# A change to a kernel

A Trainium2 kernel in raw Bass. Each change is traced through the code before it is run; then its result is given, and at the end why.

## The inputs

The reference program's inputs, by name, type and shape:

~~~text
x: float32 [64, 64, 1024]
itok_B_8_3872: int32 [64]
itok_B_0_7: int32 [64]
itok_B_0_2: int32 [64]
condB_codebook: float32 [64]
L0_cond_log_dt: float32 [64]
L0_cond_C: float32 [64, 64, 2]
L0_cond_log_A_real: float32 [64, 64]
L0_cond_A_imag: float32 [64, 64]
L0_cond_D: float32 [64]
L1_cond_W: float32 [1024, 1024]
L1_cond_Wr: float32 [8, 1024]
L1_cond_A: float32 [8, 16, 1024]
L1_cond_B: float32 [8, 1024, 16]
L2_cond_W: float32 [1024, 1024]
L2_cond_lora_A: float32 [5, 1024, 32]
L2_cond_lora_B_w: float32 [1024, 32]
L3_cond_weight: float32 [1024, 1024]
L3_cond_scale_log: float32 [1024, 8, 1]
L3_cond_lora_A: float32 [64, 1024]
L3_cond_lora_B: float32 [1024, 64]
~~~

## The kernel

This version passes the check below. Parts that the changes do not touch are left out, as marked.

~~~python
from contextlib import ExitStack
import math
import concourse.bass as bass
from concourse import mybir
F32 = mybir.dt.float32
F32R = mybir.dt.float32r
I32 = mybir.dt.int32
U32 = mybir.dt.uint32
U8 = mybir.dt.uint8
ALU = mybir.AluOpType
ACT = mybir.ActivationFunctionType
AX_X = mybir.AxisListType.X
P = 128
# ... lines 14 to 18 left out
def resid_stack_kernel(nc, x, lengths, languages, labels, codebook, log_dt, C_ri, log_A_real, A_imag, D_skip,
                       W1, Wr, A_lang, B_lang, W2, A_lab, B_lab, W3, scale_log, A3_lora, B3_lora, out):
    B, H, L = x.shape
    N = A_imag.shape[1]
    NC = L // P
    E, R, _ = A_lang.shape
    ER = E * R
    NL, _, RL = A_lab.shape
    LR = NL * RL
    R3 = A3_lora.shape[0]
    K_CODES = codebook.shape[0]
    HB = 2
    TILES = H // HB
    SPAN = 32
    LOWC = ER + E + LR
    C_H, C_LOG, C_LOW = L, L + ER, L + ER + E
    MW = L + LOWC
    EW = L + ER
    KP = 2 * P
    PARTS = P // SPAN
    MULT = SPAN + 2 * PARTS + 2
# ... lines 40 to 45 stand in the diff
        off = cursor[0] if at is None else at
        size = 4 * math.prod(shape[1:])
        t = nc.alloc_sbuf_tensor_at(name, shape, dt, offset=off)
        cursor[0] = off + (size + 31) // 32 * 32
        return t
    QUARTERS = 4
    QO = L // QUARTERS
    QT_TILES = QO // P
    QCOLS = QT_TILES * L
    FIXED = 4
    ident = place("ident", [P, P], F32)
    iota = place("iota", [P, K_CODES], F32)
    mask = place("mask", [P, NC, B], I32)
    langbias = place("langbias", [P, E], F32)
    labsel = place("labsel", [P, NL], F32)
    region_m = cursor[0]
    Mh = place("Mh", [P, NC, MW], F32R)
    Ml = place("Ml", [P, NC, MW], F32R)
    R1h = place("R1h", [P, L], F32R)
    R1l = place("R1l", [P, L], F32R)
    R2s = place("R2s", [3 * RL, L], F32R)
# ... lines 67 to 80 left out
    A3 = [place("A3a", [P, NC, QO], F32)]
    region_q = cursor[0]
    vq = place("vq", [P, QT_TILES, L], F32)
    dq = [place(f"dq{n}", [P, QT_TILES, L], F32) for n in range(2)]
    step_t = place("step_t", [P, 2, 1024], F32)
    qq = [place(f"quant{q}", [P, QT_TILES, L], F32) for q in range(QUARTERS)]
# ... lines 87 to 109 left out
    A3.append(place("A3b", [P, NC, QO], F32, at=region_lowrank))
    m32 = place("m32", [P, 2, QO], F32)
    assert cursor[0] <= after_lowrank
    over = [nc.alloc_sbuf_tensor_at(f"above{n}", [P, FIXED, QCOLS], U8, offset=at)
             for n, at in enumerate((region_q - 4 * NC * QO, region_q + 4 * (3 * QCOLS + 2 * 1024)))]
    scale8 = place("scale8", [NC, P * NC], F32, at=region_q + 4 * (4 * QCOLS + 2 * 1024))
    B3n = place("B3n", [R3, L], F32, at=region_q + 4 * (5 * QCOLS + 2 * 1024))
    B3T = place("B3T", [R3, L], F32)
    A3raw = place("A3raw", [R3, L], F32, at=region_q + 4 * (6 * QCOLS + 2 * 1024))
# ... lines 119 to 129 left out
    assert cursor[0] <= region_q + 4 * (5 * QCOLS + 2 * 1024)
    assert cursor[0] <= region_q + 4 * (5 * QCOLS + 2 * 1024)
# ... lines 132 to 167 left out
    at_quant2, at_quant3 = (region_q + 4 * (n * QCOLS + 2 * 1024) for n in (5, 6))
# ... lines 169 to 178 left out
    assert cursor[0] <= at_quant3 + 4 * QCOLS
# ... lines 180 to 198 left out
    assert cursor[0] <= region_lowrank + 4 * NC * QO, (cursor[0], region_lowrank)
    with ExitStack() as ctx:
        bank = [ctx.enter_context(nc.psum_tensor(f"bank{n}", [P, BANK], F32)) for n in range(8)]
        def sem(name):
            return ctx.enter_context(nc.semaphore(name))
        ld_kgen, ld_codes, ld_ids, ld_d = sem("ld_kgen"), sem("ld_codes"), sem("ld_ids"), sem("ld_d")
        ld_b3, ld_a3, ld_rank, ld_alang, a_turned, ld_blang, ld_la = sem("ld_b3"), sem("ld_a3"), sem("ld_rank"), sem("ld_alang"), sem("a_turned"), sem("ld_blang"), sem("ld_la")
        ld_w1, ld_scale = [sem(f"ld_w1_block{it}") for it in range(NC)], sem("ld_scale")
        ld_c = sem("ld_c")
        ld_w2, ld_w3 = [sem("ld_w2a"), sem("ld_w2b")], [sem(f"ld_w3_tile{t}") for t in range(QT_TILES)]
        kpad_stored = sem("kpad_stored")
        ident_ready, consts_ready, pool_step, bw_ready, e1_ready, a2_ready = (
            sem("ident_ready"), sem("consts_ready"), sem("pool_step"), sem("bw_ready"), sem("e1_ready"), sem("a2_ready"))
        dve_step, act_step, stage_full, stage_free = sem("dve_step"), sem("act_step"), sem("stage_full"), sem("stage_free")
        places_ready, sel_ready, early_done = sem("places_ready"), sem("sel_ready"), sem("early_done")
        nat_rem, nat_sin, nat4_ready = sem("nat_rem"), sem("nat_sin"), sem("nat4_ready")
        tab_rem, tab_sin, tab_pow, tab_moved, tab_out = sem("tab_rem"), sem("tab_sin"), sem("tab_pow"), sem("tab_moved"), sem("tab_out")
        exp_ready, exp_done, cols_ready, a3_pad = sem("exp_ready"), sem("exp_done"), sem("cols_ready"), sem("a3_pad")
        kern_full = sem("kern_full")
        kf_ready, kh_ready, kl_ready = sem("kf_ready"), sem("kh_ready"), sem("kl_ready")
        b3t_full, b3_hi, b3_lo, qt_main, qt_taken = sem("b3t_full"), sem("b3_hi"), sem("b3_lo"), sem("qt_main"), sem("qt_taken")
# ... lines 220 to 225 stand in the diff
            eng.sem_inc(passed[name], 1)
        W2_BY_PE = 2
        def deltas(q):
            return [("delta", q, n) for n in range(2 * QT_TILES)]
        def first_two(*its):
            return [("qt0", kt, it) for it in its for kt in range(2)]
        def stagings(q):
            return [("a3", q, (q + k) % QUARTERS) for k in range(QUARTERS)]
        order = [("w2t", 0, 0), ("w2t", 0, 1), ("scale",), ("qt0", 0, 0), ("w2t", 1, 0), ("w2t", 1, 1), ("qt0", 0, 1), ("qt0", 1, 0),
                 ("qt0", 1, 1), ("codesT",)] + first_two(2, 3) + [("codes",)] + first_two(4)
        order += deltas(0) + first_two(5, 6, 7)
        between = {2: deltas(1)[:2], 3: deltas(1)[2:], 5: [("nat4",)] + deltas(2)[:2], 6: deltas(2)[2:]}
        for kt in range(2, NC):
            order += [("qt", kt, 0), ("qt", kt, 1)]
            if kt == 2:
                order += [("wrt",), ("qt", 0, 3), ("qt", 1, 3)]
# ... lines 242 to 255 stand in the diff
        mno = {j: n for n, j in enumerate(j for j in order if j[0] == "m")}
        LAST_Q = QUARTERS - 1
        M_LAST = mno["m", LAST_Q, 0]
        KERN_IN = 4
        def m_bank(n):
            return bank[2 + n % 6 if n < M_LAST else 4 + n % 4]
        def m_before(n):
            return max([k + 1 for k in range(n) if m_bank(k) is m_bank(n)], default=0)
        def stage(j):
            return bank[jobno[j] % 2]
        def m_parts(q, mt):
            cols = slice(q * QO, (q + 1) * QO)
            if mt == MT:
                return slice(0, 3 * RL), R2s[:, cols], None
            if mt == NC:
                return slice(0, P), R1h[:, cols], R1l[:, cols]
            return slice(0, P), Mh[:, mt, cols], Ml[:, mt, cols]
        x_loaded, xt_loaded, out_stored = sem("x_loaded"), sem("xt_loaded"), sem("out_stored")
        toep_loaded = sem("toep_loaded")
        end_taken = sem("end_taken")
        tb_done, tb_stored, bt_loaded = sem("tb_done"), sem("tb_stored"), sem("bt_loaded")
        BY_PE = 3
        X_LOADS = HB * P // SPAN
        def load_x(i, t, loaded):
            for bh in range(HB):
                for k in range(PARTS):
                    nc.sync.dma_start(t[k * SPAN:(k + 1) * SPAN, bh, :, :],
                                      bass.AP(x.tensor, bh * SPAN * H * L + HB * i * L + k * SPAN,
                                              [[H * L, SPAN], [P, HB * NC], [1, SPAN]])).then_inc(loaded, 16)
        def load_toep(i):
            for k in range(PARTS):
                src = bass.AP(kpad.tensor, HB * i * 2 * KP + P - SPAN * k - SPAN + 1, [[1, SPAN], [KP, 2 * HB], [1, P]])
                nc.sync.dma_start(toep[k * SPAN:(k + 1) * SPAN, :, :, :].rearrange("p h t m -> p (h t) m").bitcast(F32),
                                  src).then_inc(toep_loaded, 16)
        xq_done, xT_done, xh_done, xl_done = sem("xq_done"), sem("xT_done"), sem("xh_done"), sem("xl_done")
        qb_step, qc_step, bT_done, bh_done, bl_done = sem("qb_step"), sem("qc_step"), sem("bT_done"), sem("bh_done"), sem("bl_done")
        ch_done, cl_done, z_done, z_out = sem("ch_done"), sem("cl_done"), sem("z_done"), sem("z_out")
        scan_step, sk_done, sh_done, sl_done = sem("scan_step"), sem("sk_done"), sem("sh_done"), sem("sl_done")
        t0_done = sem("t0_done")
        conv_done, x0_done, x0h_done, x0l_done = sem("conv_done"), sem("x0_done"), sem("x0h_done"), sem("x0l_done")
        lr_done, gap_done, gexp_done, hg_done = sem("lr_done"), sem("gap_done"), sem("gexp_done"), sem("hg_done")
        hgT_ready, hgTh_done, hgTl_done = sem("hgT_ready"), sem("hgTh_done"), sem("hgTl_done")
        low_done, low3_done, lowT_ready, lowTh_done, lowTl_done = (
            sem("low_done"), sem("low3_done"), sem("lowT_ready"), sem("lowTh_done"), sem("lowTl_done"))
        out_full, out_taken, gate_step, gate_low = sem("out_full"), sem("out_taken"), sem("gate_step"), sem("gate_low")
# ... lines 301 to 305 left out
        with nc.Block() as block:
            @block.sync
            def _(sp):
                def store(i):
                    for hh in range(HB):
                        sp.dma_start(bass.AP(out.tensor, (HB * i + hh) * L, [[H * L, B], [1, L]]),
# ... lines 312 to 321 left out
                def swap_b(i):
# ... lines 323 to 329 left out
                    for k in range(PARTS):
                        src = bass.AP(turned.tensor, k * SPAN, [[HB * P, SPAN], [P, HB], [SPAN * HB * P, PARTS], [1, SPAN]])
                        sp.dma_start(Bt[k * SPAN:(k + 1) * SPAN, :, :].rearrange("p h (a j) -> p h a j", a=PARTS), src).then_inc(bt_loaded, 16)
                def load_w2(ot):
# ... lines 334 to 336 left out
                    for k in range(PARTS):
                        sp.dma_start(W2s[k * SPAN:(k + 1) * SPAN, ot % 2, :].rearrange("p (c a r) -> p c a r", c=NC, a=PARTS),
                                     bass.AP(W2.tensor, ot * P * L + k * SPAN,
# ... lines 340 to 342 left out
                sp.dma_start(cb[:, :], bass.AP(codebook.tensor, 0, [[0, P], [1, K_CODES]])).then_inc(ld_codes, 16)
# ... lines 344 to 350 left out
                for k in range(R3 // SPAN):
                    sp.dma_start(B3n[k * SPAN:(k + 1) * SPAN, :].rearrange("p (a r) -> p a r", r=SPAN),
                                 bass.AP(B3_lora.tensor, k * SPAN, [[R3, SPAN], [SPAN * R3, L // SPAN], [1, SPAN]])).then_inc(ld_b3, 16)
# ... lines 354 to 356 left out
                for t in range(QT_TILES):
                    load_w3(0, t)
                def next_w2(ot):
                    if ot - 2 < W2_BY_PE:
                        sp.wait_ge(stage_full, jobno[("w2t", ot - 2, 1)] + 1)
# ... lines 362 to 365 left out
                for it in range(NC):
                    sp.dma_start(E1[:, it, L:EW].rearrange("p (e r) -> p e r", e=E),
                                 B_lang[:, it * P:(it + 1) * P, :].rearrange("e o r -> o e r")).then_inc(ld_blang, 16)
                for k in range(PARTS):
                    sp.dma_start(A_nat[k * SPAN:(k + 1) * SPAN, :].rearrange("p (c a r) -> p c a r", c=NC, a=PARTS),
                                 bass.AP(A_lang.tensor, k * SPAN, [[L, SPAN], [P, NC], [SPAN * L, PARTS], [1, SPAN]])).then_inc(ld_alang, 16)
                sp.dma_start(Wr_nat[:, :], Wr).then_inc(ld_rank, 16)
                sp.dma_start(BwIn[:, :, :], B_lab.rearrange("(t p) r -> p t r", p=P)).then_inc(ld_rank, 16)
                next_w2(3)
                next_w2(4)
                sp.wait_ge(consts_ready, 1)
                sp.dma_start(kpad[:, :, 0:P], zpad[:, :, :]).then_inc(kpad_stored, 16)
                for a in range(PARTS):
                    sp.dma_start(Drow[a * SPAN:a * SPAN + 1, :], D_skip.rearrange("(a h) -> a h", a=1)).then_inc(ld_d, 16)
                for it in range(NC):
                    sp.dma_start(LA[:, it, :, :], A_lab[:, it * P:(it + 1) * P, :].rearrange("l i r -> i l r")).then_inc(ld_la, 16)
                def next_w3(q):
                    for t in range(QT_TILES):
                        sp.wait_ge(v_used, QT_TILES * (q - 1) + t + 1)
                        load_w3(q, t)
                next_w2(5)
# ... lines 387 to 394 stand in the diff
                for half in range(2):
                    sp.wait_ge(tab_pow, half + 1)
                    for part in range(2):
                        heads = slice((2 * part + half) * HH // 2, (2 * part + half + 1) * HH // 2)
                        for t in (pow_r, pow_i):
                            sp.dma_start(t[(1 - part) * N:(2 - part) * N, heads, :], t[part * N:(part + 1) * N, heads, :]).then_inc(tab_moved, 16)
                load_q(1)
                load_T(1)
                for part, t, ready in ((0, Kh, kh_ready), (1, Kl, kl_ready)):
                    sp.wait_ge(ready, 1)
                    for a in range(PARTS):
                        sp.dma_start(bass.AP(kpad.tensor, 2 * KP * a + part * KP + P, [[SPAN, PARTS], [2 * KP * PARTS, H // PARTS], [1, SPAN]]),
                                     t[a * SPAN:a * SPAN + PARTS, :].rearrange("p (g r) -> p g r", r=SPAN).bitcast(F32)).then_inc(kpad_stored, 16)
                sp.wait_ge(kpad_stored, 16 + 32 * PARTS)
                load_toep(0)
                load_q(2)
                load_within(1)
                load_within(2)
                for i in range(TILES):
                    if i > 0:
                        sp.wait_ge(out_taken, 2 * i + 1)
# ... lines 416 to 424 left out
                for hh in range(HB):
                    sp.dma_start(bass.AP(out.tensor, (HB * LAST + hh) * L, [[H * L, B], [1, BANK]]),
                                 O[hh * B:(hh + 1) * B, 0:BANK]).then_inc(out_stored, 16)
                sp.wait_ge(end_taken, 1)
                sp.dma_start(bass.AP(out.tensor, HB * LAST * L + BANK, [[H * L, B], [1, BANK]]), O[0:B, BANK:L]).then_inc(out_stored, 16)
                sp.wait_ge(out_stored, 32 * TILES + 32)
            @block.gpsimd
            def _(pool):
                shape = [P, HB, PARTS, SPAN]
                to_B, to_C = slice(PARTS, 2 * PARTS), slice(0, PARTS)
                def expand_b(i, first=False):
# ... lines 436 to 439 left out
                    heads = bass.ds(HB * i, HB)
                    for dst, x, e in ((QB, X1T, pow_r), (Q2, X2T, pow_i)):
                        pool.tensor_tensor(dst[:, :, :, :], x[:, heads, to_B].unsqueeze(3).broadcast_to(shape),
# ... lines 443 to 445 left out
                def expand_c(i, b_before):
# ... lines 447 to 452 left out
                    heads = bass.ds(HB * i, HB)
                    for dst, x, e in ((QC, X1T, pow_r), (Q2, X2T, pow_i)):
                        pool.tensor_tensor(dst[:, :, :, :], x[:, heads, to_C].unsqueeze(3).broadcast_to(shape),
# ... lines 456 to 463 left out
                def step(ins):
                    n_step[0] += 1
                    ins.then_inc(pool_step, 1)
                    pool.wait_ge(pool_step, n_step[0])
                step(pool.memset(ident[:, :], 0.0))
                pool.affine_select(out=ident[:, :], in_=ident[:, :], compare_op=ALU.not_equal, fill=1.0, base=0,
# ... lines 470 to 487 left out
                def e1_diagonal(it):
                    pool.wait_ge(ld_w1[it], 16)
                    d = E1[:, it, it * P:(it + 1) * P]
                    pool.tensor_tensor(d, d, ident[:, :], ALU.add).then_inc(e1_ready, 1)
                def a2_diagonal(it):
                    if it < W2_BY_PE:
                        pool.wait_ge(stage_free, jobno[("w2t", it, it // 4)] + 1)
# ... lines 495 to 497 left out
                    pool.tensor_tensor(d, d, ident[:, :], ALU.add).then_inc(a2_ready, 1)
# ... lines 499 to 555 left out
                step(pool.tensor_tensor(adder[:, block[0]], ident[:, block[0]], ident[:, block[1]], ALU.add))
                step(pool.tensor_tensor(adder[:, block[1]], ident[:, block[2]], ident[:, block[3]], ALU.add))
# ... lines 558 to 562 left out
                for j in order:
                    name, *which = j
                    if j == ("lap", MT - 1):
                        pool.wait_ge(lowrank_hi, 3)
                        pool.tensor_tensor(Ml[:, :, C_H:C_LOW], AT[:, :, :], Mh[:, :, C_H:C_LOW].bitcast(F32), ALU.subtract).then_inc(lowrank_lo, 1)
                        pool.tensor_tensor(Ml[:, :, C_LOW:MW], LAp[:, 0:NC, :], Mh[:, :, C_LOW:MW].bitcast(F32), ALU.subtract).then_inc(lowrank_lo, 1)
                        pool.tensor_tensor(BLl[:, :], LAp[:, NC, :], BLh[:, :].bitcast(F32), ALU.subtract).then_inc(lowrank_lo, 1)
                    elif name == "a3" and which[0] == which[1]:
                        q = which[0]
                        pool.wait_ge(stage_free, jobno[j] + 1)
                        for t in range(QT_TILES):
                            d = A3[q % 2][:, q * QT_TILES + t, t * P:(t + 1) * P]
                            pool.tensor_tensor(d, d, ident[:, :], ALU.add).then_inc(a3_ready, 1)
                    elif name == "m":
                        q, mt = which
                        n = mno[j]
                        pool.wait_ge(m_taken, n + 1)
                        if mt == BW:
                            pool.wait_ge(m_lo, n)
                            pool.sem_inc(m_lo, 1)
                            continue
                        rows, hi, lo = m_parts(q, mt)
                        if mt == MT:
# ... lines 586 to 592 stand in the diff
                        if j == ("m", LAST_Q - 1, MT):
                            pool.wait_ge(cols_ready, 1)
                            expand_b(0, first=True)
                            pool.wait_ge(qb_step, Q_STEPS)
                        elif j == ("m", LAST_Q, 3):
                            pool.wait_ge(tab_out, 1)
                            expand_c(None, Q_STEPS)
                            pool.wait_ge(qc_step, Q_STEPS)
                        elif j == ("m", LAST_Q, 4):
                            expand_b(1)
                            pool.wait_ge(qb_step, 2 * Q_STEPS)
                        elif j == ("m", LAST_Q, 5):
                            c_lo(0)
                            pool.wait_ge(cl_done, 1)
                        elif j == ("m", LAST_Q, 6):
                            expand_b(2)
                            pool.wait_ge(qb_step, 3 * Q_STEPS)
                with pool.Fori(0, LAST - 2) as i:
                    expand_c(i + 1, Q_STEPS * (i + 3))
                    c_lo(i + 1)
                    expand_b(i + 3)
# ... lines 614 to 617 left out
            def _(pe):
                def state_transpose(i, first=False):
# ... lines 620 to 622 left out
                    for hh in range(HB):
                        last = pe.transpose(psZ[0][:, hh * P:(hh + 1) * P], QB[:, hh, :, :].rearrange("p k r -> p (k r)"), ident[:, :])
# ... lines 625 to 671 left out
                def gated_transpose(i):
                    pe.wait_ge(hg_done, i + 1)
                    pe.transpose(psT[:, 0:P], hg[:, :, :].rearrange("p e r -> p (e r)"), ident[:, :]).then_inc(hgT_ready, 1)
# ... lines 675 to 679 left out
                def low_transpose(i):
                    pe.wait_ge(low3_done, i + 1)
                    pe.transpose(psT[0:3 * RL, P:2 * P], low3[:, :, :].rearrange("p n r -> p (n r)"), ident[:, :]).then_inc(lowT_ready, 1)
# ... lines 683 to 729 left out
                for n in range(28):
                    pe.transpose(bank[6][:, 0:P], ident[:, :], ident[:, :])
                def several(j, count, one):
                    if jobno[j] >= 2:
                        pe.wait_ge(stage_free, jobno[j] - 1)
                    for n in range(count):
                        last = one(stage(j), n)
                    last.then_inc(stage_full, 1)
                def scale_t():
                    pe.wait_ge(ld_scale, 16)
                    several(("scale",), NC, lambda ps, g: pe.transpose(ps[:, g * NC:(g + 1) * NC], scale8[:, g::NC], ident[0:NC, 0:NC]))
                def delta(q, n):
# ... lines 742 to 746 left out
                    o = (q * QT_TILES + t) * P
# ... lines 748 to 750 left out
                def w2t(ot, half):
                    if half == 0:
                        pe.wait_ge(ld_w2[ot % 2], 16 * (ot // 2 + 1))
                    several(("w2t", ot, half), 4, lambda ps, n: pe.transpose(
                        ps[:, n * P:(n + 1) * P], W2s[:, ot % 2, (4 * half + n) * P:(4 * half + n + 1) * P], ident[:, :]))
                def codes_t():
                    pe.wait_ge(places_ready, 1)
                    src = (cbw[:, 3, :], tau[:, 0:K_CODES], cb[:, :])
                    several(("codesT",), 3, lambda ps, n: pe.transpose(ps[0:K_CODES, n * P:(n + 1) * P], src[n], ident[:, :]))
# ... lines 760 to 763 left out
                def nat4_t():
                    pe.wait_ge(nat4_ready, 1)
                    several(("nat4",), 4, lambda ps, n: pe.transpose(ps[:, n * H:(n + 1) * H], nat4[:, n, :], ident[0:H, 0:H]))
                def wrt():
                    pe.wait_ge(ld_rank, 32)
                    several(("wrt",), NC, lambda ps, c: pe.transpose(ps[:, c * E:(c + 1) * E], Wr_nat[:, c * P:(c + 1) * P], ident[0:E, 0:E]))
                def qt0(kt, it):
                    if it == 0:
                        pe.wait_ge(a2_ready, kt + 1)
                        pe.wait_ge(stage_free, jobno[("w2t", kt, 1)] + 1)
# ... lines 774 to 779 left out
                def qt(kt, part):
                    if part == 0:
                        pe.wait_ge(a2_ready, kt + 1)
                        if kt < W2_BY_PE:
                            pe.wait_ge(stage_free, jobno[("w2t", kt, 1)] + 1)
# ... lines 785 to 801 left out
                def lap(mt):
                    if mt == 0:
                        pe.wait_ge(ld_la, 16 * NC)
                    several(("lap", mt), NC, lambda ps, it: pe.matmul(
                        ps[:, 0:LR], E1[:, it, mt * P:(mt + 1) * P], LA[:, it, :, :].rearrange("p l r -> p (l r)"),
                        start=(it == 0), stop=(it == NC - 1)))
                def a3(q, n):
                    if n == q:
                        pe.wait_ge(quant_done, q + 1)
                    several(("a3", q, n), 2 * QT_TILES, lambda ps, m: pe.transpose(
                        ps[:, m * P:(m + 1) * P], qq[q][:, m % QT_TILES, (2 * n + m // QT_TILES) * P:(2 * n + m // QT_TILES + 1) * P], ident[:, :]))
                def kern():
                    pe.wait_ge(cols_ready, 3)
                    pe.wait_ge(tab_out, 1)
                    pe.wait_ge(m_taken, M_LAST)
                    for g in range(H // PARTS):
                        for a in range(PARTS):
                            last = pe.matmul(bank[2][a * SPAN:(a + 1) * SPAN, g * SPAN:(g + 1) * SPAN],
                                             X1T[:, PARTS * g + a:PARTS * (g + 1) + a, :].rearrange("p h k -> p (h k)"),
                                             Vt[:, PARTS * g + a, :], start=True, stop=True)
                    last.then_inc(kern_full, 1)
# ... lines 823 to 830 stand in the diff
                    if m_before(n):
                        pe.wait_ge(m_taken, m_before(n))
                    if mt == BW:
                        for kt in range(NC):
                            rows = slice(kt % 4 * RL, (kt % 4 + 1) * RL)
                            last = pe.matmul(m_bank(n)[rows, 0:QO], Bw[:, kt, :], A3[q % 2][:, kt, :], start=(kt < 4), stop=(kt >= 4))
                        last.then_inc(m_full, 1)
                        return
                    if mt == MT:
                        pe.wait_ge(m_taken, mno["m", q, BW] + 1)
                        pe.matmul(m_bank(n)[0:3 * RL, 0:QO], adder[:, :], Bw_parts[:, :], start=True, stop=True).then_inc(m_full, 1)
                        return
                    for kt in range(NC):
                        lhs = QT[:, kt, mt * P:(mt + 1) * P]
                        if (q, mt, kt) == (LAST_Q, KERN_IN, 0):
                            kern()
                        last = pe.matmul(m_bank(n)[:, 0:QO], lhs, A3[q % 2][:, kt, :], start=(kt == 0), stop=(kt == NC - 1))
                    last.then_inc(m_full, 1)
                do = dict(scale=scale_t, delta=delta, w2t=w2t, codesT=codes_t, codes=codes, nat4=nat4_t, wrt=wrt, qt0=qt0, qt=qt, lap=lap,
                          a3=a3, m=m)
                for j in order:
# ... lines 852 to 876 left out
            def _(act):
# ... lines 878 to 964 left out
                def step(ins):
                    n_step[0] += 1
                    ins.then_inc(act_step, 1)
                    act.wait_ge(act_step, n_step[0])
                def take(j, out, in_, scale=1.0):
                    act.wait_ge(stage_full, jobno[j] + 1)
                    act.activation(out, in_, ACT.Copy, scale=scale).then_inc(stage_free, 1)
# ... lines 972 to 1001 left out
                act.activation(fixed_tau[:, 0:1], ident[:, 0:1], ACT.Copy)
                act.dma_start(c_in[:, :, :], C_ri).then_inc(ld_c, 16)
                act.dma_start(len_i[:, :], bass.AP(lengths.tensor, 0, [[0, P], [1, B]])).then_inc(ld_ids, 16)
                for hh in range(HB):
                    rows = slice(hh * B, (hh + 1) * B)
                    act.dma_start(ids_i[rows, 0:1], languages.rearrange("(b a) -> b a", a=1)).then_inc(ld_ids, 16)
                    act.dma_start(ids_i[rows, 1:2], labels.rearrange("(b a) -> b a", a=1)).then_inc(ld_ids, 16)
                def nat_sine():
                    act.wait_ge(nat_rem, 1)
                    act.wait_ge(consts_ready, 1)
                    step(act.activation(nat[:, 4, :], nat[:, 3, :], ACT.Sin, scale=0.5))
                    step(act.activation(nat[:, 5, :], nat[:, 3, :], ACT.Abs))
                    act.activation(nat[:, 6, :], nat[:, 5, :], ACT.Sin, bias=half_pi[0:H, 0:1], scale=-0.5).then_inc(nat_sin, 1)
                def init_quarter(q):
                    act.activation(qq[q][:, :, :].rearrange("p t k -> p (t k)"), cb[:, 0:1].to_broadcast([P, QCOLS]), ACT.Copy).then_inc(quant_init, 1)
                def compare(q, n):
                    act.wait_ge(v_ready, q + 1)
                    act.activation(over[q // 2][:, n, :], vq[:, :, :].rearrange("p t k -> p (t k)"), ACT.Sign,
                                   bias=fixed_tau[:, n:n + 1]).then_inc(above_done, 1)
                for j in order:
                    name, *which = j
                    if name == "scale":
                        take(j, scale3[:, :, :].rearrange("p t g -> p g t"), stage(j)[:, 0:NC * NC].rearrange("p (g t) -> p g t", t=NC))
                    elif name == "delta":
# ... lines 1026 to 1031 stand in the diff
                            compare(0, 3)
                        elif (q, n) == (2, 1):
                            compare(1, 2)
                            compare(1, 3)
                    elif name == "w2t":
                        ot, half = which
                        take(j, A2[:, 4 * half:4 * half + 4, ot * P:(ot + 1) * P], stage(j)[:, :].rearrange("p (t k) -> p t k", t=4))
                    elif name == "codesT":
                        take(j, codesT[:, :, :], stage(j)[0:K_CODES, 0:3 * P].rearrange("p (n k) -> p n k", n=3))
                        act.wait_ge(b3t_full, 1)
                        act.activation(B3s[0:R3, :], B3T[:, :], ACT.Copy, scale=0.5).then_inc(b3_hi, 1)
                        act.wait_ge(ld_a3, 16)
                        for rows in (slice(0, R3), slice(R3, 2 * R3)):
                            act.activation(A3hh[rows, :], A3raw[:, :], ACT.Copy).then_inc(b3_hi, 1)
                        init_quarter(0)
                    elif name == "codes":
                        take(j, steps[:, :, :], stage(j)[:, 0:2 * K_CODES].rearrange("p (n k) -> p n k", n=2))
                    elif name == "nat4":
                        act.wait_ge(stage_full, jobno[j] + 1)
                        for part, rows in enumerate((lo_n, hi_n)):
                            act.activation(tabs2[rows, :, :], stage(j)[rows, 0:2 * H].rearrange("p (q h) -> p q h", q=2)[:, :, part * HH:(part + 1) * HH],
                                           ACT.Copy)
# ... lines 1054 to 1066 left out
                        act.activation(QT[:, kt, 0:BANK], bank[s][:, :], ACT.Copy)
                        act.activation(QT[:, kt, BANK:L], bank[s + 1][:, :], ACT.Copy).then_inc(qt_taken, 1)
                        if j == ("qt0", 1, NC - 1):
                            compare(0, 0)
                            compare(0, 1)
                    elif name == "qt":
                        kt, part = which
                        if part < 2:
                            continue
                        act.wait_ge(qt_full, kt + 1)
                        act.activation(QT[:, kt, L:EW], bank[4 + 3 * (kt % 2)][:, 0:ER], ACT.Copy).then_inc(qt_free, 1)
                        if kt == 2:
                            nat_sine()
                        if kt in (3, 5, 6):
                            init_quarter((3, 5, 6).index(kt) + 1)
                        if kt == 4:
                            compare(1, 0)
                            compare(1, 1)
                    elif name == "lap":
                        mt = which[0]
                        if mt == 0:
# ... lines 1088 to 1093 stand in the diff
                            act.activation(Mh[:, :, C_H:C_LOW], AT[:, :, :], ACT.Copy).then_inc(lowrank_hi, 1)
                            act.activation(Mh[:, :, C_LOW:MW], LAp[:, 0:NC, :], ACT.Copy).then_inc(lowrank_hi, 1)
# ... lines 1096 to 1103 stand in the diff
                        n = mno[j]
                        act.wait_ge(m_full, n + 1)
                        if mt == BW:
                            act.activation(Bw_parts[:, :], m_bank(n)[:, 0:QO], ACT.Copy).then_inc(m_taken, 1)
                            if q == LAST_Q:
                                for hh in range(HB):
                                    x_hi(1, hh)
                            continue
                        rows, hi, _ = m_parts(q, mt)
                        act.activation(hi, m_bank(n)[rows, 0:QO], ACT.Copy)
                        if n == 0:
                            act.wait_ge(lowrank_lo, 3)
                        if n >= 2:
                            act.wait_ge(m_lo, n - 1)
                        act.activation(m32[rows, n % 2, :], m_bank(n)[rows, 0:QO], ACT.Copy).then_inc(m_taken, 1)
                        if q == 1 and mt < FIXED:
                            compare(3, mt)
                        if j == ("m", 2, 0):
                            exponentials()
                        elif j == ("m", 2, 1):
                            sines(0)
# ... lines 1125 to 1160 left out
                act.dma_start(bass.AP(out.tensor, (HB * LAST + 1) * L + BANK, [[H * L, B], [1, BANK]]), O[B:2 * B, BANK:L]).then_inc(out_stored, 16)
            @block.vector
            def _(dve):
# ... lines 1164 to 1198 left out
                LEVELS = ((0, ODD, BEFORE_ODD), (1, slice(3, 4), slice(1, 2)), (1, slice(5, 6), slice(3, 4)), (0, EVEN, BEFORE_EVEN))
                def carry(i, level):
                    power, dst, src = LEVELS[level]
# ... lines 1202 to 1206 left out
                    dve.scalar_tensor_tensor(ZZ[:, dst, :, :], ZZ[:, src, :, :], coef[:, bass.ds(i, 1), power, 0],
                                             ZZ[:, dst, :, :], ALU.mult, ALU.add).then_inc(scan_step, 1)
                def carry_across(i, level):
                    power, dst, src = LEVELS[level]
                    dve.wait_ge(scan_step, SCAN_STEPS * i + 3 * level + 1)
                    hold(dve, "dve")
                    for to, of, n in ((0, 1, 2), (1, 0, 1)):
                        dve.scalar_tensor_tensor(ZZ[:, dst, to, :], ZZ[:, src, of, :], coef[:, bass.ds(i, 1), power, n],
                                                 ZZ[:, dst, to, :], ALU.mult, ALU.add).then_inc(scan_step, 1)
# ... lines 1216 to 1232 left out
                    def step(ins):
                        done[0] += 1
                        ins.then_inc(gate_step, 1)
                        dve.wait_ge(gate_step, GATE_STEPS * i + done[0])
# ... lines 1237 to 1319 left out
                def step(ins):
                    n_step[0] += 1
                    ins.then_inc(dve_step, 1)
                    dve.wait_ge(dve_step, n_step[0])
                def exp_to(dst, src, rows, w):
# ... lines 1325 to 1336 left out
                    step(dve.tensor_tensor(dst, t[5], bits.bitcast(F32), ALU.mult))
                def reduce_angle(dst, ang, tmp):
                    step(dve.tensor_scalar(tmp, ang, 1.0 / (2 * math.pi), MAGIC, ALU.mult, ALU.add))
                    step(dve.tensor_scalar(tmp, tmp, MAGIC, None, ALU.subtract))
                    step(dve.scalar_tensor_tensor(dst, tmp, -TWO_PI[0], ang, ALU.mult, ALU.add))
                    step(dve.scalar_tensor_tensor(dst, tmp, -TWO_PI[1], dst, ALU.mult, ALU.add))
                    return dve.scalar_tensor_tensor(dst, tmp, -TWO_PI[2], dst, ALU.mult, ALU.add)
# ... lines 1344 to 1375 left out
                dve.wait_ge(stage_free, jobno[("scale",)] + 1)
# ... lines 1377 to 1386 left out
                dve.wait_ge(stage_free, jobno[("codesT",)] + 1)
# ... lines 1388 to 1393 left out
                dve.wait_ge(stage_free, jobno[("codes",)] + 1)
# ... lines 1395 to 1415 left out
                n_ch = QCOLS // CH
                BITS = K_CODES.bit_length() - 1
                assert K_CODES == 1 << BITS
                def rise_from(k, at, vf, qf):
                    k = nc.s_assert_within(k, 0, K_CODES - 1 - FIXED, skip_runtime_bounds_check_because="k is below n_kept")
                    assert n_ch == 2
                    for c in range(n_ch):
                        dve.wait_ge(dve_step, at - 1 + c)
                        dve.tensor_scalar(step_t[:, c, :], vf[:, c * CH:(c + 1) * CH], kept_tau[:, FIXED:][:, bass.ds(k, 1)], rise[:, FIXED:][:, bass.ds(k, 1)],
# ... lines 1425 to 1472 left out
                groups = QT_TILES * NC
                for q in range(QUARTERS):
                    tiles = slice(q * QT_TILES, (q + 1) * QT_TILES)
                    vf, df, qf = (t[:, :, :].rearrange("p t k -> p (t k)") for t in (vq, dq[q % 2], qq[q]))
                    vg, qg = (t[:, :, :].rearrange("p t (g k) -> p (t g) k", g=NC) for t in (vq, qq[q]))
                    inv_g, scale_g = (t[:, tiles, :].rearrange("p t g -> p (t g)").unsqueeze(2).broadcast_to([P, groups, P])
                                      for t in (inv_scale3, scale3))
                    dve.wait_ge(stage_free, jobno[("delta", q, 2 * QT_TILES - 1)] + 1)
                    for t in range(QT_TILES):
                        dve.wait_ge(ld_w3[t], 16 * (q + 1))
                        step(dve.tensor_tensor(vq[:, t, :], vq[:, t, :], dq[q % 2][:, t, :], ALU.add))
# ... lines 1484 to 1500 left out
                                    for u in range(2):
                                        rise_from(first + 2 * pair + u, done + (2 * pair + u) * per, vf, qf)
                            dve.wait_ge(dve_step, done + per * worth)
                            hold(dve, "dve")
                        with dve.Else():
                            dve.sem_inc(dve_step, per * worth)
                        done += per * worth
                    n_step[0] = base + per * (K_CODES - 1)
                    if q == 1:
                        w2_turn(7)
                    dve.wait_ge(v_ready, q + 1)
                    dve.wait_ge(quant_init, q + 1)
                    for n in range(FIXED):
                        dve.wait_ge(above_done, FIXED * q + n + 1)
                        step(dve.scalar_tensor_tensor(qf, over[q // 2][:, n, :], fixed_rise[:, n:n + 1], qf, ALU.mult, ALU.add))
                    if q == 0:
                        w2_turn(4)
                        a_turn()
                    for t in range(QT_TILES):
                        step(dve.tensor_tensor(qq[q][:, t, :], qq[q][:, t, :], vq[:, t, :], ALU.subtract))
                        dve.tensor_tensor(qq[q][:, t, :], qq[q][:, t, :], vq[:, t, :], ALU.add).then_inc(v_used, 1)
# ... lines 1522 to 1532 stand in the diff
                def angles(half):
                    rows = slice(half * HH // 2, (half + 1) * HH // 2)
                    tb = [P, HH // 2, MULT]
                    step(dve.tensor_tensor(theta[:, rows, :], tabs2[:, 1, rows].unsqueeze(2).broadcast_to(tb),
                                           mrow[:, :].unsqueeze(1).broadcast_to(tb), ALU.mult))
                    reduce_angle(rem[:, rows, :], theta[:, rows, :], turns[:, rows, :]).then_inc(tab_rem, 1)
                angles(0)
                angles(1)
                halves = (slice(0, N), slice(N, 2 * N))
                for half in range(2):
                    rows = slice(half * HH // 2, (half + 1) * HH // 2)
                    heads = (rows, slice(HH + half * HH // 2, HH + (half + 1) * HH // 2))
                    sine, cosine = theta[:, rows, :], turns[:, rows, :]
                    dve.wait_ge(tab_sin, half + 1)
                    step(dve.scalar_tensor_tensor(rem[:, rows, :], sine, -2.0, sine, ALU.mult, ALU.mult))
                    dve.wait_ge(exp_done, 1)
                    for part, own in zip(halves, heads):
                        step(dve.scalar_tensor_tensor(pow_r[part, own, :], rem[part, rows, :], 1.0, expo[part, rows, :], ALU.add, ALU.mult))
                    step(dve.scalar_tensor_tensor(theta[:, rows, :], sine, 2.0, cosine, ALU.mult, ALU.mult))
                    step(dve.tensor_tensor(pow_i[halves[0], heads[0], :], theta[halves[0], rows, :], expo[halves[0], rows, :], ALU.mult))
                    dve.tensor_tensor(pow_i[halves[1], heads[1], :], theta[halves[1], rows, :], expo[halves[1], rows, :], ALU.mult).then_inc(tab_pow, 1)
                    dve.wait_ge(tab_pow, half + 1)
                dve.wait_ge(tab_moved, 128)
                def read(mt):
                    dve.wait_ge(m_full, mno["m", LAST_Q, mt] + 1)
# ... lines 1558 to 1614 left out
def kernel(**inputs):
# ... lines 1616 to 1620 left out
    for name in _INS:
        a = np.ascontiguousarray(inputs[name])
        arrays[f"in_{name}"] = a
        args.append(nc.dram_tensor(f"in_{name}", a.shape, mybir.dt.from_np(a.dtype), kind="ExternalInput").ap())
    shape = inputs["x"].shape
    args.append(nc.dram_tensor("out_x", shape, F32, kind="ExternalOutput").ap())
# ... lines 1627 to 1629 left out
~~~

## The check

Each version is built for the chip and then run in the instruction-level simulator with its race detector on. The run must end, and the outputs must be finite and agree with the reference within bounds. A version can fail by a data race, a semaphore race, a deadlock, NaN or inf, wrong values, a read of memory that it has not written, or a refusal by the build. The simulator fills memory that was never written with NaN and refuses most reads of bytes that still belong to an earlier tile. The race detector takes semaphore waits and drains, with what follows from them, as order. Queue order serves between TensorE's matmuls and transposes, except in the row-tile case below; on another engine it does not order a compute instruction's write after an earlier compute instruction's read, whatever the distance. It also counts as data races, when nothing orders them, two engines on one PSUM bank and 32-partition quadrant, reads included; two matmuls from different row tiles of one tiling mode into one bank and quadrant; and two Pool instructions in which different Q7 cores both read or both write the same 16 partitions, the cores being counted from each operand's start partition. A wait on an engine's compute instruction covers its earlier compute instructions. Most reads of SBUF or PSUM bytes last written under another tensor's name are refused, padding included.

## Change 1, to the kernel above

~~~diff
--- before.py
+++ after.py
@@ -40,6 +40,8 @@
     assert (B, N, ER, LR, HB * B, L // SPAN) == (64, 64, 128, 160, P, SPAN)
     MT = EW // P
     kpad = nc.dram_tensor("kpad", [H, 2, KP], F32, kind="Internal").ap()
+    TURNED = 2
+    quarters = nc.dram_tensor("quarters", [TURNED, P, 2 * L], F32, kind="Internal").ap()
     turned = nc.dram_tensor("turned", [P, HB * P], F32, kind="Internal").ap()
     cursor = [(nc.sbuf_base + 31) // 32 * 32]
     def place(name, shape, dt, at=None):
@@ -220,6 +222,7 @@
         quant_init, quant_done, v_used = sem("quant_init"), sem("quant_done"), sem("v_used")
         v_ready, above_done, w2_turned, nat_decay = sem("v_ready"), sem("above_done"), sem("w2_turned"), sem("nat_decay")
         qt_full, qt_free, a3_ready = sem("qt_full"), sem("qt_free"), sem("a3_ready")
+        q_turned, q_stored, a3_loaded = sem("q_turned"), sem("q_stored"), [sem(f"a3_loaded{q}") for q in range(TURNED)]
         m_full, m_taken, m_lo, lowrank_hi, lowrank_lo = sem("m_full"), sem("m_taken"), sem("m_lo"), sem("lowrank_hi"), sem("lowrank_lo")
         passed = {e: sem(f"waits_passed_{e}") for e in ("dve", "pool")}
         def hold(eng, name):
@@ -242,14 +245,14 @@
             order += between.get(kt, []) + [("qt", kt, 2), ("qt", kt, 3)]
         order += deltas(3)[:2]
         for mt in range(MT):
-            order += [("lap", mt)] + stagings(0)[mt:mt + 1]
+            order.append(("lap", mt))
         order += deltas(3)[2:]
         BW = MT + 1
         for q in range(QUARTERS):
             for mt in range(MT + 1):
                 order += [("m", q, BW)] if mt == MT - 1 else []
                 order += [("m", q, mt)]
-                if q + 1 < QUARTERS and mt in (2, 4, 6, 7):
+                if TURNED <= q + 1 < QUARTERS and mt in (2, 4, 6, 7):
                     order.append(stagings(q + 1)[(2, 4, 6, 7).index(mt)])
         jobs = [j for j in order if j[0] not in ("b3t", "qt0", "qt", "m")]
         jobno = {j: n for n, j in enumerate(jobs)}
@@ -387,8 +390,23 @@
                 next_w2(6)
                 next_w3(1)
                 next_w2(7)
-                for q in range(2, QUARTERS):
-                    next_w3(q)
+                def store_quarter(q):
+                    sp.wait_ge(q_turned, QT_TILES * (q + 1))
+                    for a in range(PARTS):
+                        dst = bass.AP(quarters.tensor, q * P * QCOLS + a * SPAN, [[QCOLS, SPAN], [P, QT_TILES * NC], [SPAN * QCOLS, PARTS], [1, SPAN]])
+                        sp.dma_start(dst, dq[q][a * SPAN:(a + 1) * SPAN, :, :].rearrange("p t k -> p (t k)").rearrange(
+                            "p (n k j) -> p n k j", k=PARTS, j=SPAN)).then_inc(q_stored, 16)
+                def load_quarter(q):
+                    sp.wait_ge(q_stored, 16 * PARTS * (q + 1))
+                    sp.dma_start(A3[q][:, :, :], quarters[q].rearrange("p (c o) -> p c o", c=NC)).then_inc(a3_loaded[q], 16)
+                store_quarter(0)
+                next_w3(2)
+                store_quarter(1)
+                sp.wait_ge(quant_done, 2)
+                load_quarter(0)
+                sp.wait_ge(lowrank_lo, 3)
+                load_quarter(1)
+                next_w3(3)
                 sp.wait_ge(stage_full, jobno[stagings(2)[-1]] + 1)
                 load_x(0, X, x_loaded)
                 load_x(0, XT, xt_loaded)
@@ -586,7 +604,8 @@
                             rows = slice(2 * RL, 3 * RL)
                             lo = hi = hi[2 * RL:3 * RL, :]
                             pool.wait_ge(m_lo, n)
-                            pool.wait_ge(a3_ready, QT_TILES * min(q + 2, QUARTERS))
+                            if q + 2 > TURNED:
+                                pool.wait_ge(a3_ready, QT_TILES * (min(q + 2, QUARTERS) - TURNED))
                         pool.tensor_tensor(lo, m32[rows, n % 2, :], hi.bitcast(F32), ALU.subtract).then_inc(m_lo, 1)
                         if mt == MT:
                             pool.wait_ge(m_lo, n + 1)
@@ -823,8 +842,11 @@
                 def m(q, mt):
                     n = mno[("m", q, mt)]
                     if mt == 0:
-                        pe.wait_ge(stage_free, jobno[stagings(q)[-1]] + 1)
-                        pe.wait_ge(a3_ready, QT_TILES * (q + 1))
+                        if q < TURNED:
+                            pe.wait_ge(a3_loaded[q], 16)
+                        else:
+                            pe.wait_ge(stage_free, jobno[stagings(q)[-1]] + 1)
+                            pe.wait_ge(a3_ready, QT_TILES * (q + 1 - TURNED))
                         if q == 0:
                             pe.wait_ge(qt_free, NC)
                             pe.wait_ge(bw_ready, 3)
@@ -1026,6 +1048,7 @@
                         q, n = which
                         if n == 0 and q >= 2:
                             act.wait_ge(quant_done, q - 1)
+                            act.wait_ge(q_stored, 16 * PARTS * (q - 1))
                         take(j, dq[q % 2][:, n // 2, n % 2 * BANK:(n % 2 + 1) * BANK], stage(j)[:, :])
                         if (q, n) == (1, 1):
                             compare(0, 2)
@@ -1088,6 +1111,7 @@
                             act.wait_ge(a_turned, 1)
                         take(j, LAp[:, mt, :], stage(j)[:, 0:LR])
                         if 4 <= mt < 4 + FIXED:
+                            act.wait_ge(q_turned, QT_TILES)
                             compare(2, mt - 4)
                         if mt == MT - 1:
                             act.wait_ge(stage_free, jobno[j] + 1)
@@ -1096,8 +1120,6 @@
                             act.activation(BLh[:, :], LAp[:, NC, :], ACT.Copy).then_inc(lowrank_hi, 1)
                     elif name == "a3":
                         q, n = which
-                        if (q, n) == (0, 0):
-                            act.wait_ge(quant_done, 2)
                         take(j, A3[q % 2][:, 2 * n:2 * n + 2, :], stage(j)[:, :].rearrange("p (t o) -> p t o", t=2))
                     else:
                         q, mt = which
@@ -1522,11 +1544,19 @@
                     dve.wait_ge(v_used, QT_TILES * (q + 1))
                     step(dve.tensor_tensor(qg, qg, scale_g, ALU.mult))
                     dve.tensor_tensor(qf, qf, df, ALU.add).then_inc(quant_done, 1)
+                    if q < TURNED:
+                        dve.wait_ge(quant_done, q + 1)
+                        for t in range(QT_TILES):
+                            d = qq[q][:, t, (q * QT_TILES + t) * P:(q * QT_TILES + t + 1) * P]
+                            step(dve.tensor_tensor(d, d, ident[:, :], ALU.add))
+                            dve.transpose(df.rearrange("p (c t k j) -> p t c k j", c=NC, k=PARTS, j=SPAN)[:, t],
+                                          qq[q][:, t, :].rearrange("p (c k r) -> p c k r", c=NC, k=PARTS)).then_inc(q_turned, 1)
                     if q == 0:
                         w2_turn(5)
                         nat_rest()
                 dve.wait_ge(quant_done, QUARTERS)
-                dve.wait_ge(stage_full, jobno[stagings(1)[-1]] + 1)
+                dve.wait_ge(q_turned, QT_TILES * TURNED)
+                dve.wait_ge(q_stored, 16 * PARTS * TURNED)
                 tb = [P, HH, MULT]
                 dve.tensor_tensor(expo[:, :, :], tabs2[:, 0, :].unsqueeze(2).broadcast_to(tb), mrow[:, :].unsqueeze(1).broadcast_to(tb),
                                   ALU.mult).then_inc(exp_ready, 1)
~~~

### Trace

1. Diff inventory.
- DRAM `quarters` [2, 128, 2048] is added, as are semaphores `q_turned`, `q_stored` and `a3_loaded[0..1]`.
- `order` loses stagings(0) and stagings(1), so `jobno` and the bank 0/1 parity shift.
- SP gains `store_quarter`/`load_quarter`, and `next_w3(2)`/`next_w3(3)` are interleaved with them.
- Pool's `a3_ready` wait at MT is rebased.
- PE `m(q,0)` waits on `a3_loaded[q]` for q<2.
- ACT gains `q_stored` before delta(2,0) and delta(3,0) and `q_turned` before compare(2,·). It loses `quant_done` 2 at a3(0,0).
- DVE adds `ident` into `qq[q]`, transposes into `dq[q]`, and swaps its final PE wait for `q_turned`/`q_stored`.

2. Sizes. The assertion gives L=1024, so QO=256, QT_TILES=2, QCOLS=2048 and NC=8. `[TURNED, P, 2 * L]` matches the row pitch QCOLS. EW=1152 gives MT=9 and BW=10.

3. Is the layout right? The old staging gave A3[k, c, t*128+r] = qq[r, t, c*128+k]. The 32×32 transpose gives df[32a+i, c, t, k, j] = qq[32a+j, t, 128c+32k+i]. Flat column is 256c+128t+32k+j = 128n+32k+j with n=2c+t. The store for `a` sends it to row 32k+i, column 128n+32a+j: offset `a*SPAN`, steps QCOLS, P, SPAN*QCOLS, 1. For c=1, t=1, k=2, i=3, a=1, j=5 the cell is row 67, column 421. The old formula gives k'=67, c=1, o=128+37=165, and 256+165=421. Four values of a, 16 n and 32 j cover 2048 columns; k and i cover 128 rows. Nothing is left unwritten.

4. Diagonal. The old line added at chunk `q*QT_TILES+t`, columns t*P. The new one adds at `qq[q][:, t, (q*QT_TILES+t)*P ...]`, the same block transposed, and identity is symmetric. It happens once: Pool's diagonal branch needs an "a3" job, and these exist now only for q=2, 3.

5. Operand rules. DVE works SBUF to SBUF in 32×32 blocks, both dims divisible by 32, as the Trainium skill's DMA page has it. Both operands start at partition 0. The SBUF side of each store steps partitions only in dim 0, with 4 dims like the `A_nat` load. Descriptors are 32·16·4=2048 runs of 128 B, far below 65,535 per engine.

6. DVE hazards in the new block. `df` is read by the `quant_done` add; `dve.wait_ge(quant_done, q + 1)` precedes the overwrite. The ident add is wrapped in `step`, so its transpose sees it. Transpose t=0 and the t=1 add touch different `qq` tiles. `ident` was written by Pool long before; DVE has waited on `stage_free`, downstream of PE transposes that use it.

7. Overwriting `dq[0]`: ACT delta(2,0) waits `q_stored` 64, all four DMAs of store 0. `dq[1]`: delta(3,0) waits 128. Both close the DMA reads.

8. Can `q_stored` ≥ 64 be met by a mix of stores 0 and 1? Both use one semaphore, which the DMA page warns about. Store 1 issues after `q_turned` 4, so after DVE q=1. That needs `above_done` 8, hence compare(1,3), which ACT issues at delta (2,1), after its own wait on 64. Store 1 therefore cannot start before store 0 has all landed. SP's later wait on 64 finds it already met.

9. A3a bytes. `over[0]` sits at region_q − 8192, exactly A3a's 8192 bytes. It is read by DVE in q=0 and 1. SP waits `quant_done` 2 before `load_quarter(0)`, and that increment follows the `above_done` loop. The next overwrite, staging (2,·) after m(1,2), follows ACT's `m_full` for every m(0,·).

10. `over[1]` is `quant0`: region_q+4*(3*QCOLS+2048). compare(2,·) now overwrites it after `q_turned` 2, by which both transposes of `qq[0]` have finished. PE no longer reads it.

11. A3b bytes lie at `region_lowrank`. The load waits `lowrank_lo` 3. Pool's third increment follows `lowrank_hi` 3, which follows ACT's take of lap 8 and so PE's laps. The former first write came after m(0,2), slightly later. Could m(0,0..2) read those bytes? Their operands are QT and A3[0]; `Bw` was already needed at m(0,BW), later than the old write. The map of that region is left out.

12. PE start of m(0,0). Removed: stage_free and a3_ready. Kept: qt_free 8 and bw_ready 3. `a3_loaded[0]` 16 has one DMA only. `adder` at m(0,MT) is ordered through `m_taken`, since ACT at n=0 waits `lowrank_lo` 3, after Pool's adder steps. For q=1 `a3_loaded[1]` covers. For q=2, a3_ready is 2·(3−2)=2; for q=3, 4. Pool increments 2 per quarter, reaching 2 then 4. Pool's MT waits: q=0 none, q=1 2, q=2 4, q=3 4; the diagonal for q+1 comes at mt=2, before each.

13. Deadlock? ACT delta(2,0) needs store 0. SP reaches it past next_w3(1) (`v_used` 2) and next_w2(7), after w2_turn(5), which DVE issues at the end of q=0. DVE q=0 needs compares (0,0..3), the last at delta(1,1), earlier in ACT's order. nat_sine at kt=2 is earlier too. Delta(3,0) needs store 1: SP passes next_w3(2) with `v_used` 4; DVE q=1 needs quant_init 2 (kt=3), compares at kt=4 and delta(2,1), all earlier on ACT. No cycle.

14. SP then blocks on `lowrank_lo` 3 before next_w3(3). Laps 4..7 hold compare(2,·), needing `v_ready` 3, hence the w3(2) load, already issued, and delta(2,3), before the laps. Quarter 3's weights are needed only for compare(3,0) at m(1,0), after m(0,·), which needs only load 0. It ends.

15. DVE's removed wait implied PE past m(0,7). What replaces it? `quant_done` 4 needs `above_done` 16, from compare(3,3) at ACT m(1,3), behind `m_full` of m(1,3), which is stronger. `q_stored` 128 frees `dq`; `qq[0]`, `qq[1]` are now read by DVE alone.

16. Stage banks: `stage(j)` and `several` both use the new `jobno`; dropping jobs keeps alternation and the `jobno-1` wait. SP's stagings(2) reference still exists. Any reference to quarter 0 or 1 staging in unseen lines cannot be judged.

17. Weighing. Layout, counts and order close. The riskiest access is the load of A3b over the low-rank area, closed by `sp.wait_ge(lowrank_lo, 3)`; next is the shared `q_stored`, closed by ACT's wait before compare(1,2). The forecast is a pass.

Verdict before the run: it passes the check (chance of passing: 82 in 100).

### Result

The version passed the check. It also gave the right result on a Trainium2 chip.

## Why change 1 passed

A near version failed with a semaphore race:

~~~text
SemaphoreRace: SP (I-266) increments semaphore 172:a3_loaded from 16 to 32 and is not ordered after PE (I-2227)'s wait for it >= 16, which can be met by SP (I-263) (incremented it to 16) and also by this update: on hardware the wait may pass after either.
~~~

From that version to this one:

~~~diff
--- before.py
+++ after.py
@@ -223,5 +223,5 @@
         v_ready, above_done, w2_turned, nat_decay = sem("v_ready"), sem("above_done"), sem("w2_turned"), sem("nat_decay")
         qt_full, qt_free, a3_ready = sem("qt_full"), sem("qt_free"), sem("a3_ready")
-        q_turned, q_stored, a3_loaded = sem("q_turned"), sem("q_stored"), sem("a3_loaded")
+        q_turned, q_stored, a3_loaded = sem("q_turned"), sem("q_stored"), [sem(f"a3_loaded{q}") for q in range(TURNED)]
         m_full, m_taken, m_lo, lowrank_hi, lowrank_lo = sem("m_full"), sem("m_taken"), sem("m_lo"), sem("lowrank_hi"), sem("lowrank_lo")
         passed = {e: sem(f"waits_passed_{e}") for e in ("dve", "pool")}
@@ -399,5 +399,5 @@
                 def load_quarter(q):
                     sp.wait_ge(q_stored, 16 * PARTS * (q + 1))
-                    sp.dma_start(A3[q][:, :, :], quarters[q].rearrange("p (c o) -> p c o", c=NC)).then_inc(a3_loaded, 16)
+                    sp.dma_start(A3[q][:, :, :], quarters[q].rearrange("p (c o) -> p c o", c=NC)).then_inc(a3_loaded[q], 16)
                 store_quarter(0)
                 next_w3(2)
@@ -844,5 +844,5 @@
                     if mt == 0:
                         if q < TURNED:
-                            pe.wait_ge(a3_loaded, 16 * (q + 1))
+                            pe.wait_ge(a3_loaded[q], 16)
                         else:
                             pe.wait_ge(stage_free, jobno[stagings(q)[-1]] + 1)
~~~

The easiest place to break is the hand-over of the two reloaded quarters to PE. SP issues `load_quarter(0)`, then `sp.wait_ge(lowrank_lo, 3)`, then `load_quarter(1)`. Nothing there waits for load 0 to land. `lowrank_lo` reaches 3 after the `lap` jobs, which PE runs before `m(0, 0)`, so it does not show that PE has passed its wait for load 0.

With one shared semaphore, PE's wait for 16 (likely the one in `m(0, 0)`) can be met by load 0 or by increments of load 1. The message says this: I-266 takes `a3_loaded` from 16 to 32 and is not ordered after PE's wait for >= 16.

The Trainium skill's page on DMA bandwidth and descriptors gives the hardware side. Up to 16 engines each post +1, so two DMAs in flight on one semaphore can fill the count before the first has landed, and the page asks for one semaphore per in-flight slot.

This version makes a list of TURNED = 2 semaphores. Load q increments `a3_loaded[q]` and PE runs `pe.wait_ge(a3_loaded[q], 16)`. Each semaphore has one DMA and one full count.

`q_stored` is still shared but safe. Store 1 needs `q_turned` 4, hence `compare(1, 3)`, which ACT issues after its own wait for `q_stored` 64.

The trace in hindsight. Step 12 decided it: "`a3_loaded[0]` 16 has one DMA only" is the point that the near version lacks, and step 8 gives the matching argument for the shared `q_stored`. The weighing ranked the A3b load and `q_stored` as riskiest and left out `a3_loaded`.



Step 11 left the map of the `region_lowrank` bytes open, step 13 relied on unseen lines for what `next_w2(7)` waits on, and step 16 left unseen references to the removed stagings open. The pass shows that none of these fails in the check. The chip run separately gave a right result.

To carry over. When a change issues several DMAs whose completions are awaited one by one, check that each later DMA's issue is ordered after the wait for the earlier count, or after the increments which that wait counts. Otherwise each needs its own semaphore, because increments of the later DMA can meet the earlier wait.
